# A change to a kernel

A Trainium2 kernel in raw Bass. Each change is traced through the code before it is run; then its result is given, and at the end why.

## The inputs

From the reference program:

~~~python
kernel_name = 'mk_cond_seq_d4_seqx_r4_a05c5b'
~~~

The reference program's inputs, by name, type and shape:

~~~text
x: float32 [4, 512, 512]
cond_2048: float32 [4, 512]
pos_BxS: int32 [4, 512]
mask_1x1xSxS_ff0: float32 [1, 1, 512, 512]
L0_cond_W_ada: float32 [1024, 512]
L0_cond_b_ada: float32 [1024]
L0_cond_Wq: float32 [512, 512]
L0_cond_Wkd: float32 [128, 512]
L0_cond_Wku: float32 [128, 128]
L0_cond_Wvu: float32 [128, 128]
L0_cond_Wo: float32 [512, 512]
L1_cond_ln1_w: float32 [512]
L1_cond_ln1_tw: float32 [512, 512]
L1_cond_ln2_w: float32 [512]
L1_cond_ln2_tw: float32 [512, 512]
L1_cond_Wq: float32 [512, 512]
L1_cond_Wk: float32 [64, 512]
L1_cond_Wv: float32 [64, 512]
L1_cond_Wo: float32 [512, 512]
L1_cond_Wg: float32 [2048, 512]
L1_cond_Wu: float32 [2048, 512]
L1_cond_Wd: float32 [512, 2048]
L2_cond_Wqkv: float32 [1536, 512]
L2_cond_q_bias: float32 [512]
L2_cond_v_bias: float32 [512]
L2_cond_scale_mul_log: float32 [1, 16, 1, 1]
L2_cond_Wproj: float32 [512, 512]
L2_cond_bproj: float32 [512]
L2_cond_Wada: float32 [3072, 512]
L2_cond_bada: float32 [3072]
L2_cond_Wfc1: float32 [2048, 512]
L2_cond_bfc1: float32 [2048]
L2_cond_Wfc2: float32 [512, 2048]
L2_cond_bfc2: float32 [512]
L3_cond_W1: float32 [8, 64, 256]
L3_cond_b1: float32 [8, 256]
L3_cond_W2: float32 [8, 256, 64]
L3_cond_b2: float32 [8, 64]
L3_cond_emb_W: float32 [512, 1024]
L3_cond_emb_b: float32 [1024]
L3_cond_ln_g: float32 [512]
L3_cond_ln_b: float32 [512]
L3_cond_out_W: float32 [512, 512]
L3_cond_out_b: float32 [512]
~~~

## The kernel

This version passes the check below. Parts that the changes do not touch are left out, as marked.

~~~python
from contextlib import ExitStack
from dataclasses import dataclass
import numpy as np
import concourse.bass as bass
from concourse import mybir
F32 = mybir.dt.float32
F32R = mybir.dt.float32r
I32 = mybir.dt.int32
ALU = mybir.AluOpType
ACT = mybir.ActivationFunctionType
AX_X = mybir.AxisListType.X
P = 128
B, T, D = 4, 512, 512
C = D // P
TT = T // P
HID = 2048
HC = 256
NCH = HID // HC
# ... lines 19 to 26 left out
    def pool(self, k, e, b, at): pass
# ... lines 28 to 69 left out
        for due in after(s.name, b, "reduce", 0):
# ... lines 71 to 74 left out
class Ada:
    name = "ada"
    def __init__(s, cond, w, loaded, rows, sel, mod, modb, plus, combs, first_loaded, cols_loaded, cond_loaded):
        s.cond, s.w, s.loaded, s.rows, s.sel, s.mod, s.modb = cond, w, loaded, rows, sel, mod, modb
        s.plus, s.combs = plus, combs
        s.first_loaded, s.cols_loaded, s.cond_loaded = first_loaded, cols_loaded, cond_loaded
# ... lines 81 to 86 left out
    def pe(s, k, e, b, kind, j, after):
        bank = s.tab.claim(e, s, b, kind, j, after)
        if kind == "block":
# ... lines 90 to 95 left out
            e.wait_ge(*s.loaded(j))
            for c in range(C):
                mm = e.matmul(bank[32 * c:32 * c + 32, :], s.cond[:, int(j >= 4), c, :], s.w(j)[:, c, :],
                              start=True, stop=True)
        else:
            for due in after(s.name, b, "row", j):
                e.wait_ge(*due)
            for t in range(4):
                mm = e.matmul(bank[:, B * t:B * t + B], s.rows[:, j % 2, t * P:(t + 1) * P], s.sel, start=True, stop=True)
        mm.then_inc(k.done["pe"], 1)
# ... lines 106 to 142 left out
class Woven(Step):
    def __init__(s, seq):
        s.orders = {n: [] for n in NAMES}
        s.i = {}
        for stage, b, name, kind, index in seq:
            s.orders[name].append((stage, b, kind, index))
            s.i[(stage.name, b, kind, index)] = (name, len(s.orders[name]))
        s.n = {n: len(order) for n, order in s.orders.items()}
    def waiter(s, k, at):
        past = dict.fromkeys(NAMES, 0)
        def after(name, b, kind, index):
            who, n = s.i[(name, b, kind, index)]
            if n <= past[who]:
                return []
            past[who] = n
            return [(k.done[who], at[who] + n)]
# ... lines 159 to 161 left out
        after = s.waiter(k, at)
        for stage, batch, kind, index in s.orders["pe"]:
# ... lines 164 to 166 left out
        after = s.waiter(k, at)
        for stage, batch, kind, index in s.orders["act"]:
# ... lines 169 to 171 left out
        after = s.waiter(k, at)
        for stage, batch, kind, index in s.orders["dve"]:
            stage.dve(k, e, batch, kind, index, after)
    def pool(s, k, e, b, at):
        start_wait(k, e, at, "act", "dve", "pe", "pool")
        after = s.waiter(k, at)
        for stage, batch, kind, index in s.orders["pool"]:
# ... lines 179 to 186 stand in the diff
    def beats(s, b):
        squares = [("act", "square", c) for c in range(C)]
        scales = [("dve", "scale", c) for c in range(C)]
        adds = [("pool", "vsum", i) for i in range(3)]
        tail = [adds, [], [("pe", "var", 0), ("act", "log", 0), ("act", "inverse", 0)]]
# ... lines 192 to 197 stand in the diff
                [("pe", "mean", 0)] + [op for c in range(C) for op in (("dve", "centre", c), ("act", "square", c))]] \
            + tail + [ends]
    def reader(s, kind, index):
        return ("centre", C - 1) if kind == "mean" else ("log", 0)
    def pe(s, k, e, b, kind, i, after):
        bank = s.tab.claim(e, s, b, kind, i, after)
        for due in after(s.name, b, "xsum" if kind == "mean" else "vsum", 2):
            e.wait_ge(*due)
        e.matmul(bank, k.ones[:], k.t1[:, 0, :], start=True, stop=True).then_inc(k.done["pe"], 1)
    def pool(s, k, e, b, kind, i, after):
        if kind == "xsum" and i < 2:
            if s.x_loaded and i == 0:
                e.wait_ge(*s.x_loaded(b))
            for c in (2 * i, 2 * i + 1):
                for key in s.x_ready(b, c):
                    for due in after(*key):
                        e.wait_ge(*due)
            for key in s.t_free(b):
                for due in after(*key):
                    e.wait_ge(*due)
            ins = e.tensor_tensor(k.t1[:, i, :], s.x(b, 2 * i), s.x(b, 2 * i + 1), ALU.add)
        elif kind == "vsum" and i < 2:
            for due in after(s.name, b, "square", 2 * i + 1):
                e.wait_ge(*due)
            ins = e.tensor_tensor(k.t1[:, 2 * i, :], k.t1[:, 2 * i, :], k.t1[:, 2 * i + 1, :], ALU.add)
        else:
            for due in after(s.name, b, kind, 1):
                e.wait_ge(*due)
            other = 1 if kind == "xsum" else 2
            ins = e.tensor_tensor(k.t1[:, 0, :], k.t1[:, 0, :], k.t1[:, other, :], ALU.add)
        ins.then_inc(k.done["pool"], 1)
    def act(s, k, e, b, kind, c, after):
# ... lines 230 to 242 left out
        elif kind == "log":
# ... lines 244 to 249 left out
            ins = e.activation(k.sd, s.tab.at[(s.name, b, "var", 0)], ACT.Ln, bias=s.eps, scale=1.0)
        elif kind == "inverse":
# ... lines 252 to 254 left out
            ins = e.activation(k.rstd, k.sd, ACT.Exp, scale=-0.5)
        elif kind == "shift":
            if s.func is not ACT.Identity:
                k.act_set = "silu"
            for due in after(s.name, b, "scale", c):
                e.wait_ge(*due)
# ... lines 261 to 267 stand in the diff
            for due in after(s.name, b, "centre", c):
                e.wait_ge(*due)
            ins = e.activation(s.x(b, c), s.x(b, c), ACT.Identity, bias=s.extra(b, c), scale=1.0)
        ins.then_inc(k.done["act"], 1)
    def dve(s, k, e, b, kind, c, after):
        if kind == "centre":
            for due in after(s.name, b, "mean", 0):
                e.wait_ge(*due)
            for key in s.h_free(b):
# ... lines 277 to 282 stand in the diff
            if s.rms:
                for key in s.h_free(b):
                    for due in after(*key):
# ... lines 286 to 289 left out
            for key in s.mod_ready:
# ... lines 291 to 297 left out
class Group:
    mats: object
    by: str
# ... lines 301 to 306 stand in the diff
    def beats(s, b):
        return [[("pe", "mm", g), (group.by, "put", g)] for g, group in enumerate(s.groups)]
    def reader(s, kind, g):
        return ("put", g)
# ... lines 311 to 316 stand in the diff
            for key in needs:
                for due in after(*key):
                    e.wait_ge(*due)
            mm = e.matmul(bank[:, columns], lhsT, rhs, start=start, stop=stop)
        mm.then_inc(k.done["pe"], 1)
    def put_waits(s, e, b, g, after):
        for due in after(s.name, b, "mm", g):
            e.wait_ge(*due)
        for key in s.groups[g].free(b) if s.groups[g].free else ():
            for due in after(*key):
                e.wait_ge(*due)
    def act(s, k, e, b, kind, g, after):
        s.put_waits(e, b, g, after)
        s.groups[g].put(e, b, s.tab.at[(s.name, b, "mm", g)]).then_inc(k.done["act"], 1)
    def dve(s, k, e, b, kind, g, after):
        s.put_waits(e, b, g, after)
        s.groups[g].put(e, b, s.tab.at[(s.name, b, "mm", g)]).then_inc(k.done["dve"], 1)
class SideRope:
    def __init__(s, name, tiles, ready, perm, tmp_free, loaded):
        s.name, s.tiles, s.ready, s.perm, s.tmp_free, s.loaded = name, tiles, ready, perm, tmp_free, loaded
    def beats(s, b):
        return [[("pe", "perm", g), ("dve", "sin", g), ("pool", "cos", g), ("pool", "add", g)]
                for g in range(len(s.tiles(b)))]
    def reader(s, kind, g):
        return ("sin", g)
    def pe(s, k, e, b, kind, g, after):
        bank = s.tab.claim(e, s, b, kind, g, after)
        for due in after(*s.ready(b, g)):
            e.wait_ge(*due)
        if g == 0 and b == 0:
            e.wait_ge(*s.loaded(b))
        e.matmul(bank, s.perm, s.tiles(b)[g], start=True, stop=True).then_inc(k.done["pe"], 1)
    def dve(s, k, e, b, kind, g, after):
        for due in after(s.name, b, "perm", g):
            e.wait_ge(*due)
        for key in [(s.name, b, "add", g - 2)] if g >= 2 else s.tmp_free(b):
            for due in after(*key):
                e.wait_ge(*due)
        if g == 0:
            e.wait_ge(*s.loaded(b))
        e.tensor_tensor(k.ropet[:, g % 2, :], s.tab.at[(s.name, b, "perm", g)], k.sinr[:], ALU.mult).then_inc(k.done["dve"], 1)
    def pool(s, k, e, b, kind, g, after):
        z = s.tiles(b)[g]
        if kind == "cos":
            for due in after(s.name, b, "perm", g):
                e.wait_ge(*due)
            if g == 0:
                e.wait_ge(*s.loaded(b))
            ins = e.tensor_tensor(z, z, k.cosr[:], ALU.mult)
        else:
            for due in after(s.name, b, "sin", g):
                e.wait_ge(*due)
            for due in after(s.name, b, "cos", g):
                e.wait_ge(*due)
            ins = e.tensor_tensor(z, z, k.ropet[:, g % 2, :], ALU.add)
        ins.then_inc(k.done["pool"], 1)
class SideQK:
    def __init__(s, name, z, ready):
        s.name, s.z, s.ready = name, z, ready
    def beats(s, b):
        tiles = [(w, c) for c in range(C) for w in range(2)]
        return [[("act", "square", (0, c)) for c in range(C)],
                [("pe", "sum", 0)] + [("act", "square", (1, c)) for c in range(C)], [],
                [("pe", "sum", 1), ("dve", "guard", 0), ("act", "log", 0), ("act", "inverse", 0)], []] + \
            [[("pe", "spread", wc), ("dve", "scale", wc)] for wc in tiles]
    def reader(s, kind, index):
        return ("guard", 0) if kind == "sum" else ("scale", index)
    def pe(s, k, e, b, kind, i, after):
        if kind == "sum":
# ... lines 386 to 389 left out
            for c in range(C):
                mm = e.matmul(bank[32 * c:32 * c + 32, :], k.strip[:, i, :], k.t1[:, c, :], start=i == 0, stop=i == 1)
        else:
# ... lines 393 to 396 left out
            rows = slice(32 * c, 32 * c + 32)
            mm = e.matmul(bank, k.spread[rows, w, :], k.rstd[rows, :], start=True, stop=True)
        mm.then_inc(k.done["pe"], 1)
# ... lines 400 to 434 left out
class Experts:
    def __init__(s, name, up, down, hide, y, b1, b2, loaded, x_ready, hide_free, y_free):
        s.name, s.up, s.down, s.hide, s.y, s.b1, s.b2 = name, up, down, hide, y, b1, b2
        s.loaded, s.x_ready, s.hide_free, s.y_free = loaded, x_ready, hide_free, y_free
    def beats(s, b):
        all_beats = []
        for q in range(C + 1):
            if q < C:
                all_beats += [[(name, kind, (q, t, h)) for name, kind in (("pe", "up"), ("act", "gelu"))
                               for h in range(2)] for t in range(2)]
            if q >= 1:
                all_beats.append([("pe", "down", q - 1), (("act", "dve")[q % 2], "put", q - 1)])
        return all_beats
# ... lines 448 to 452 left out
    def pe(s, k, e, b, kind, index, after):
        bank = s.tab.claim(e, s, b, kind, index, after)
        if b == 0:
            e.wait_ge(*s.loaded)
        if kind == "up":
# ... lines 458 to 460 left out
            rows = slice(64 * h, 64 * h + 64)
            mm = e.matmul(bank, s.up(q, t)[rows, :], k.xs(b, q)[rows, :], start=True, stop=True)
# ... lines 463 to 471 left out
        mm.then_inc(k.done["pe"], 1)
# ... lines 473 to 493 left out
        for due in after(s.name, b, "down", index):
            e.wait_ge(*due)
        for key in s.y_free(b):
# ... lines 497 to 500 left out
class Heads:
    def __init__(s, name, H, PT, q, kk, v, out, vhead, bias_loaded, tiles_of, q_ready, k_ready, v_ready, out_free,
                 prob_fresh=(), turned_fresh=(), k_loaded=None):
        s.name, s.H, s.PT, s.q, s.k, s.v, s.out, s.vhead = name, H, PT, q, kk, v, out, vhead
        s.bias_loaded, s.tiles_of = bias_loaded, tiles_of
        s.q_ready, s.k_ready, s.v_ready, s.out_free = q_ready, k_ready, v_ready, out_free
        s.prob_fresh, s.turned_fresh = prob_fresh, turned_fresh
        s.k_loaded, s.biased = k_loaded, bias_loaded is not None
        s.dv = D // H
        s.per = H // C
        s.units = [(c, ip, i, hl) for c in range(C) for ip in range(2) for i in (2 * ip, 2 * ip + 1)
                   for hl in range(s.per)]
        s.U = len(s.units)
        s.G = 2 * s.per
        s.first = {}
        s.released = "max" if s.biased else "exp"
# ... lines 517 to 526 left out
    def pe(s, k, e, b, kind, u, after):
# ... lines 528 to 573 left out
        mm.then_inc(k.done["pe"], 1)
# ... lines 575 to 577 left out
        for due in after(s.name, b, "turn", u):
# ... lines 579 to 584 left out
        for key in s.turned_fresh if b == 0 else ():
# ... lines 586 to 599 left out
        for key in s.prob_fresh if b == 0 else ():
# ... lines 601 to 632 left out
    def act(s, k, e, b, kind, u, after):
        if kind == "exp":
# ... lines 635 to 641 left out
            ins = e.activation(prob, prob if s.biased else k.bank(n % 4)[:, 0:s.width(u)], ACT.Exp,
                               bias=s.stat(k, k.nmax, b, u), scale=-1.0 if s.biased else 1.0,
# ... lines 644 to 656 left out
    tab.at, tab.before, read_by, sums, turns, sides = {}, {}, {}, {}, 0, 0
    for ops, side_banks in segments:
        for stage, b, name, kind, index in ops:
# ... lines 660 to 683 left out
        key = (stage.name, b, kind, index)
        if key in tab.before:
# ... lines 686 to 692 left out
    for first, last, beats in streams:
# ... lines 694 to 708 left out
    for m, count in enumerate(per):
# ... lines 710 to 763 left out
def three(wh, wl, xh, xl):
    return [(wh, xh), (wh, xl), (wl, xh)]
class Pair:
    def __init__(s, name, h, high, low, ready, free):
        s.name, s.h, s.high, s.low, s.ready, s.free = name, h, high, low, ready, free
    def beats(s, b):
        return [[("act", "high", c), ("dve", "low", c)] for c in range(C)]
    def act(s, k, e, b, kind, c, after):
        for due in after(*s.ready(b, c)):
            e.wait_ge(*due)
        for key in s.free(b):
            for due in after(*key):
                e.wait_ge(*due)
        e.activation(s.high(b, c), s.h(b, c), ACT.Copy).then_inc(k.done["act"], 1)
    def dve(s, k, e, b, kind, c, after):
        for due in after(s.name, b, "high", c):
            e.wait_ge(*due)
        for key in s.free(b):
# ... lines 782 to 787 stand in the diff
        s.name, s.gated, s.W, s.pieces, s.staged, s.loaded = name, gated, W, pieces, staged, loaded
        s.up, s.down, s.norm, s.pair = up, down, norm, pair
        s.split_free, s.tile_free, s.hidden_free = split_free, tile_free, hidden_free
        s.hbias, s.gamma = hbias, gamma
        s.ups = 2 if gated else 1
        a, z = NCH - 2, NCH - 1
        s.steps = [(0, 0), (0, 1), (1, 0), (1, 1), (0, 2), (0, 3), (1, 2), (1, 3)] + \
            [(j, q) for j in range(2, a) for q in range(B)] + \
            [(a, 0), (a, 1), (z, 0), (a, 2), (a, 3), (z, 1), (z, 2), (z, 3)]
        s.at_step = {jq: st for st, jq in enumerate(s.steps)}
        s.first = [min(s.at_step[(j, q)] for q in range(B)) for j in range(NCH)]
        s.last = [max(s.at_step[(j, q)] for q in range(B)) for j in range(NCH)]
        s.ended = [s.at_step[(z, q)] for q in range(B)]
# ... lines 801 to 830 left out
    def pe(s, k, e, b, kind, index, after):
        bank = s.tab.claim(e, s, b, kind, index, after)
        if kind == "up":
# ... lines 834 to 842 left out
            mats = [m for c in range(C) for m in
                    three(*[s.up(v, j % 2, c, w, t) for v in range(2)], s.pair.high(q, c), s.pair.low(q, c))]
        else:
# ... lines 846 to 850 left out
            mats = [mt for t in range(2) for mt in
                    three(*[s.down(v, j % 2, t, m) for v in range(2)],
                          k.hidH[:, st % 2, t, :], k.hidL[:, st % 2, t, :])]
        for i, (lhsT, rhs) in enumerate(mats):
            mm = e.matmul(bank, lhsT, rhs, start=i == 0, stop=i == len(mats) - 1)
        mm.then_inc(k.done["pe"], 1)
    def hidden_waits(s, e, b, st, after):
        for key in [(s.name, b, "down", (st - 2, C - 1))] if st >= 2 else s.hidden_free:
# ... lines 859 to 881 left out
    def dve(s, k, e, b, kind, index, after):
        if kind in ("high", "low"):
            j, p = divmod(index, len(s.pieces))
            o, w = s.pieces[p]
            high = s.W[0][j % 2][:, o:o + w]
            if kind == "high":
                e.wait_ge(*s.loaded(index))
# ... lines 889 to 911 left out
        else:
# ... lines 913 to 922 left out
            ins = e.scalar_tensor_tensor(out=k.xs(q, m), in0=s.tab.at[(s.name, b, "down", index)],
                                         scalar=1.0 if s.gamma is None else s.gamma(q, m),
                                         in1=k.xs(q, m), op0=ALU.mult, op1=ALU.add)
        ins.then_inc(k.done["dve"], 1)
class Kit:
    pass
def conditioned_stack(nc, a, out):
    ctx = ExitStack()
    with ctx:
        def sb(name, shape, dt=F32):
# ... lines 933 to 943 stand in the diff
        k.sd, k.rstd = k.Pb[:, 0, :], k.Pb[:, 1, :]
        k.ident = sb("ident", [P, P])
        k.ones = sb("ones", [P, P])
# ... lines 947 to 959 left out
        def place(name, offset, shape, dt=F32):
            with ExitStack() as scope:
                if offset:
                    scope.enter_context(nc.sbuf_tensor(f"sb_{name}_offset", [P, offset], F32))
                return scope.enter_context(nc.sbuf_tensor("sb_" + name, shape, dt))
        W = place("W", 0, [P, 8192])
        k.bias = place("bias", 8192, [P, TT, T])
# ... lines 967 to 969 left out
        PT = place("PT", 30464, [P, 2, 4, TT, 2 * P])
# ... lines 971 to 980 left out
        V2 = [place(f"V2{i}", o, [P, TT, D]) for i, o in enumerate((25600, 28416))]
        vbias = place("vbias", 27648, [P, T])
        k.spread = place("spread", 28160, [P, 2, P])
        pair_at = ((13312, 15360), (8192, 21504), (23552, 30464), (32512, 6144))
        HH = [place(f"HH{b}", pair_at[b][0], [P, C, T], F32R) for b in range(B)]
        HL = [place(f"HL{b}", pair_at[b][1], [P, C, T], F32R) for b in range(B)]
        k.hidH = place("hidH", 17408, [P, 2, 2, T], F32R)
        k.hidL = place("hidL", 19456, [P, 2, 2, T], F32R)
        tiles = place("tiles", 37632, [P, 2, T])
        k.tile = lambda t: tiles[:, t, :]
        staged1 = [place("staged10", 25600, [P, 2048]), place("staged11", 27648, [P, 1024])]
        staged2 = [place("staged20", 25600, [P, 2048]), place("staged21", 4096, [P, 2048])]
        split1 = [[place(f"Ws1{v}{i}", o, [P, 3072], F32R) for i, o in enumerate(at)]
# ... lines 994 to 999 stand in the diff
        hide = place("experts", 13312, [P, 2 * C, T])
        Y = place("Y", 0, [P, 3, C, T])
        high = lambda b, c: HH[b][:, c, :]
        low = lambda b, c: HL[b][:, c, :]
        k.work = A[:, :, :, :].rearrange("p v c t -> p (v c) t")
        k.pos = k.work[:, 6, :].bitcast(I32)
        k.done = {n: sem(n + "_done") for n in NAMES}
        l_x = [sem(f"l_x{b}") for b in range(B)]
        l_first, l_rope, l_cols, l_cond = sem("l_first"), sem("l_rope"), sem("l_cols"), sem("l_cond")
        l_ada = [sem(f"l_ada{i}") for i in range(3)]
        k.s_angle, l_wo0 = sem("s_angle"), sem("l_wo0")
        l_w = [sem(f"l_w{i}") for i in range(2)]
        l_w3 = sem("l_w3")
        l_bias = [sem(f"l_bias{i}") for i in range(2)]
        k.l_pos = sem("l_pos")
        l_vb = sem("l_vb")
# ... lines 1016 to 1022 stand in the diff
        one = lambda b: bass.ds(b, 1)
        k.xs = lambda b, c: x[:, c, one(b), :].rearrange("p o t -> p (o t)")
        modc = lambda tile: (lambda b, c: mod[:, tile + c, one(b)])
        combc = lambda i: (lambda b, c: comb[:, i, c, one(b)])
        hN = lambda b, c: k.hN[:, c, :]
        rq = lambda b, c: k.R[:, b % 2, 0, c, :]
        rk = lambda b, c: k.R[:, b % 2, 1, c, :]
        attended = lambda b, c: A[:, b % 2, c, :]
        COLS = [("L1_cond_ln1_w", 4), ("L1_cond_ln2_w", 4), ("L2_cond_q_bias", 4), ("L2_cond_bproj", 4),
                ("L2_cond_bfc1", 16), ("L2_cond_bfc2", 4), ("L3_cond_b1", 16), ("L3_cond_b2", 4),
                ("L3_cond_ln_g", 4), ("L3_cond_ln_b", 4), ("L3_cond_out_b", 4)]
        col, o = {}, 0
        for name, n in COLS:
            col[name] = cols[:, o:o + n]
            o += n
        MODB = [("L0_cond_b_ada", 0, 8), ("L2_cond_bada", 16, 24), ("L3_cond_emb_b", 40, 8)]
        def view(w, base, width, n=C):
            return w[:, base:base + n * width].rearrange("p (c m) -> p c m", c=n)
# ... lines 1041 to 1048 stand in the diff
        def wide(name):
            return col[name].unsqueeze(2).to_broadcast([P, C, B])
        combs = [(comb[:, 0], mod[:, 8:12, :], wide("L1_cond_ln1_w"), ALU.mult, [("mod", 2)]),
                 (comb[:, 1], mod[:, 12:16, :], wide("L1_cond_ln2_w"), ALU.mult, [("mod", 3)]),
# ... lines 1053 to 1056 left out
                 (comb[:, 4], comb[:, 4], mod[:, 44:48, :], ALU.add, [("comb", 5), ("mod", 11)])]
        n_cols = len(COLS) + 2
        BLOCKS = ADA * P // D
# ... lines 1060 to 1063 left out
        full, inv_root = slice(0, T), float(1 / np.sqrt(np.float32(32)))
        latent = k.t1[:, 3, :]
        def product(w, g, src, needs):
            return [(full, w[:, c, g * P:(g + 1) * P], src(c), c == 0, c == C - 1, needs(c)) for c in range(C)]
        def act_copy(dst, scale=1.0, bias=None):
            if bias is None:
                return lambda e, b, bank: e.activation(dst(b), bank, ACT.Copy, scale=scale)
            return lambda e, b, bank: e.activation(dst(b), bank, ACT.Identity, bias=bias, scale=scale)
# ... lines 1072 to 1078 left out
        LAST = 4 * NCH - 1
        scores_end = lambda name, b: [(name, b, "scores", last_unit[name])]
        values_end = lambda name, b: [(name, b, "values", 7)]
        mlp_up = lambda name, st: [(name, 0, "up", (st, 1, 1 if name == "mlp1" else 0))]
        mlp_down = lambda name, st: [(name, 0, "down", (st, C - 1))]
# ... lines 1084 to 1091 left out
        def qk_free(name):
            def keys(b):
                p = two_before(name, b)
                if name == "heads2" and not p:
                    return (mlp_up("mlp1", ended[0]), mlp_down("mlp1", LAST))[b]
                return scores_end(*p) if p else []
            return keys
        def v_free(name):
            def keys(b):
                p = two_before(name, b)
                if name == "heads2" and not p:
                    return [("mlp1", 0, "low", n) for n in (2 * NCH - 2, 2 * NCH - 1)]
                return values_end(*p) if p else []
            return keys
# ... lines 1106 to 1112 left out
        shifted = lambda name, b: (lambda c: [(name, b, "shift", c)])
# ... lines 1114 to 1120 left out
        norm0 = SideNorm("norm0", k.xs, hN, modc(0), modc(4), eps5[:, 0:1], lambda b, c: [],
                         lambda b: [("proj0", b - 1, "mm", 5)] if b else [],
                         lambda b: [("proj0", b - 1, "mm", 6)] if b else [],
                         mod_ready=[("ada", 0, "mod", 0), ("ada", 0, "mod", 1)], x_loaded=lambda b: (l_x[b], 16))
        v0 = lambda b: V01[:, b % 2, :]
        proj0 = SideLinear("proj0", [
            Group(lambda b: product(wkd, 0, hsrc, shifted("norm0", b)), "act", act_copy(lambda b: latent),
                  free=lambda b: [("norm0", b, "var", 0)], load=load0)] + [
            Group(lambda b, g=g: product(wq0, g, hsrc, shifted("norm0", b)), "act",
                  act_copy(lambda b, g=g: rq(b, g), inv_root), free=qk_free("heads0")) for g in range(C)] + [
            Group(lambda b: [(slice(j * P, (j + 1) * P), latent[:, j * P:(j + 1) * P], wvu, True, True,
                              [("proj0", b, "put", 0)]) for j in range(TT)], "dve", dve_copy(v0),
                  free=v_free("heads0"))] + [
# ... lines 1134 to 1143 left out
        norm1 = SideNorm("norm1", k.xs, hN, combc(0), None, eps6[:, 0:1], lambda b, c: [("post0", b, "put", c)],
                         lambda b: [("proj1", b - 1, "mm", 5) if b else ("proj0", B - 1, "mm", 5)],
                         lambda b: [("norm1", b - 1, "inverse", 0)] if b else [("proj0", B - 1, "mm", 6)], rms=True,
                         mod_ready=[("ada", 0, "comb", len(combs) - 1)])
        v1 = lambda b: V01[:, b % 2, 0:TT * 64]
        proj1 = SideLinear("proj1", [
            Group(lambda b: product(wk1, 0, hsrc, scaled("norm1", b)), "act", act_copy(lambda b: rk(b, 0)),
                  free=qk_free("heads1"), load=(l_w[1], 48))] + [
# ... lines 1152 to 1155 left out
                  lambda e, b, bank: e.tensor_copy(v1(b), bank[:, 0:TT * 64]), free=v_free("heads1"))])
# ... lines 1157 to 1159 left out
        heads1 = Heads("heads1", 8, PT, rq, lambda b, c: rk(b, 0), lambda b, j, h: v1(b)[:, j * 64:(j + 1) * 64], attended,
# ... lines 1161 to 1163 left out
        def beats(*parts):
            return [ops for stage, b in parts for ops in
                    ([(stage, b, *op) for op in beat] for beat in stage.beats(b))]
# ... lines 1167 to 1187 left out
        def mlp_norm(n, A, Bias, before_h, before_t, spare=(), **more):
# ... lines 1189 to 1192 left out
            free = [scores_end(heads, 2), [(f"post{n}", 2, "mm", C - 1), *spare]] + \
                [[(f"post{n}", 3, "mm", C - 1)] + values_end(heads, 3)] * 2
            pair = Pair(f"pair{n}", hN, high, low, lambda b, c: (norm.name, b, "shift" if Bias else "scale", c),
                        lambda b: free[b])
            return norm, pair
        norm1b, pair1 = mlp_norm(1, combc(1), None, [("proj1", B - 1, "mm", 5)], [("norm1", B - 1, "scale", C - 1)],
                                 rms=True)
        norm2 = SideNorm("norm2", k.xs, hN, modc(24), modc(32), eps6[:, 0:1],
                         lambda b, c: [("mlp1", 0, "add", (ended[b], c))],
# ... lines 1202 to 1223 stand in the diff
                       lambda b, c: ("qk2", b, "scale", (1, c)), lambda b: ("proj2", b, "put", 11), out_free("heads2"),
                       prob_fresh=mlp_down("mlp1", LAST), turned_fresh=mlp_down("mlp1", LAST))
        post2 = post(2, wo2, modc(16), free=lambda b, g: [("norm2", b, "extra", g)], load=(l_wo2, 16))
        sides2 = []
        for m in range(B - 1):
            side = [] if m else [[]] * 4
            side += beats((norm2, m + 1), (proj2, m + 1))
            if m:
                late = beats((post2, m - 1))
# ... lines 1233 to 1259 left out
        for layer, loads in ((1, [2, 1] * NCH), (2, [2] * NCH)):
# ... lines 1261 to 1268 left out
        def mlp(n, gated, W, staged, pieces, norm, pair, before, hbias=None, gamma=None):
# ... lines 1270 to 1273 left out
        mlp1 = mlp(1, True, split1, staged1, [(0, 2 * C * HC), (2 * C * HC, 2 * D)], norm1b, pair1,
# ... lines 1275 to 1278 left out
        def ahead(stage):
# ... lines 1280 to 1282 left out
            start = [sum(len(parts) for parts in steps[:st]) for st in range(LAST + 3)]
# ... lines 1284 to 1286 left out
        first, parts, start = ahead(mlp1)
        sides01.append(beats((norm1b, 0)) + [[]] * 4 + among(beats((post1, 2)), beats((pair1, 0)) + mlp1.split(0)) +
                       beats((norm1b, 1), (pair1, 1), (norm1b, 2)) + [[]])
        attention01 = weave(tab, [(heads0, b) for b in range(B)] + [(heads1, b) for b in range(B)], sides01,
                            closing=[[], first[0], [], first[1], first[2], first[3]])
# ... lines 1292 to 1297 stand in the diff
        first, parts, start = ahead(mlp2)
        sides2.append(beats((norm2b, 0)) + among(beats((post2, 2)), beats((pair2, 0)) + mlp2.split(0)) +
                      beats((norm2b, 1)) + [[]])
        attention2 = weave(tab, [(heads2, b) for b in range(B)], sides2, opening=qk[7:],
                           closing=[[], first[0], [], first[1]])
        hidden2 = fold(parts, (0, 2, beats((pair2, 1))), (0, 4, beats((post2, 3))), (2, 3, mlp2.split(1)),
                       (start[1], start[3], beats((norm2b, 2), (pair2, 2))),
                       (start[3], start[5], beats((norm2b, 3), (pair2, 3))))
# ... lines 1306 to 1334 left out
        def _(e):
            def done(*key):
                name, n = whole.i[key]
                e.wait_ge(k.done[name], n)
# ... lines 1339 to 1344 left out
            for n, (name, j) in enumerate(blocks):
                if n >= 3:
                    done("ada", 0, "block", n - 3)
                e.dma_start(wada[n % 3][:], rows(name)[:, :, j * D:(j + 1) * D]).then_inc(l_ada[n % 3], 16)
                for b in {0: (0,), 4: (1,), 8: (2, 3)}.get(n, ()):
                    e.dma_start(x[:, :, b, :], xrows[:, :, b, :]).then_inc(l_x[b], 16)
                if n == 5:
                    e.dma_start(k.bias[:], a["mask0"].rearrange("(i p) t -> p i t", p=P)).then_inc(l_bias[0], 16)
                    for name, _ in COLS:
                        e.dma_start(col[name], a[name]).then_inc(l_cols, 16)
                    e.dma_start(k.smul[:], a["L2_cond_scale_mul_log"]).then_inc(l_cols, 16)
                    e.dma_start(k.strip[:], a["strip"].rearrange("w p m -> p w m")).then_inc(l_cols, 16)
                if n == 9:
                    e.dma_start(wo0, rows("L0_cond_Wo")).then_inc(l_wo0, 16)
                    for dst, name in ((wk1, "L1_cond_Wk"), (wv1, "L1_cond_Wv"), (wo1, "L1_cond_Wo")):
                        e.dma_start(dst, rows(name)).then_inc(l_w[1], 16)
# ... lines 1361 to 1369 left out
            for b in range(B):
# ... lines 1371 to 1379 left out
                if b == 0:
                    e.dma_start(wq1, rows("L1_cond_Wq")).then_inc(l_wq1, 16)
            for j in range(NCH):
                if j == 0:
                    done("rope1", B - 1, "add", 4)
                else:
                    done("mlp1", 0, "low", 2 * j - 2)
                wup = staged1[0][:].rearrange("p (c w m) -> p c w m", c=C, w=2)
                for w, name in enumerate(("L1_cond_Wg", "L1_cond_Wu")):
                    e.dma_start(wup[:, :, w, :], rows(name)[:, :, j * HC:(j + 1) * HC]).then_inc(l_m[0], 16)
                if j:
# ... lines 1391 to 1411 stand in the diff
                elif j:
                    done("proj2", B - 1, "mm", 11)
                else:
                    done(*values_end("heads2", 2)[0])
                e.dma_start(staged2[j % 2][:, 0:C * HC].rearrange("p (c m) -> p c m", c=C),
                            rows("L2_cond_Wfc1")[:, :, j * HC:(j + 1) * HC]).then_inc(l_m[j % 2], 16)
                e.dma_start(staged2[j % 2][:, C * HC:C * HC + 2 * D].rearrange("p (t m) -> p t m", t=2),
                            rows("L2_cond_Wfc2")[:, 2 * j:2 * j + 2, :]).then_inc(l_m[j % 2], 16)
                if j == 3:
# ... lines 1421 to 1426 left out
                    e.dma_start(wout3[:], rows("L3_cond_out_W")).then_inc(l_w3, 16)
# ... lines 1428 to 1432 left out
        def _(e):
# ... lines 1434 to 1442 left out
            e.dma_start(wkd, rows("L0_cond_Wkd")).then_inc(l_w[0], 16)
            e.dma_start(wq0, rows("L0_cond_Wq")).then_inc(l_w[0], 16)
# ... lines 1445 to 1464 left out
def _layout(inputs):
    g = {n: np.asarray(v) for n, v in inputs.items()}
    T_ = lambda w: np.ascontiguousarray(w.T)
    column = lambda v: np.ascontiguousarray(v.reshape(-1, P).T)
    o = {"x": np.ascontiguousarray(g["x"].transpose(2, 0, 1)), "condT": T_(g["cond_2048"]),
# ... lines 1470 to 1477 stand in the diff
        o[n] = g[n]
    for n in ("L1_cond_ln1_w", "L1_cond_ln2_w", "L2_cond_q_bias", "L2_cond_bproj", "L2_cond_bfc1",
              "L2_cond_bfc2", "L3_cond_b1", "L3_cond_b2", "L3_cond_ln_g", "L3_cond_ln_b", "L3_cond_out_b",
              "L0_cond_b_ada", "L2_cond_bada", "L3_cond_emb_b"):
        o[n] = column(g[n])
    o["L2_cond_v_bias"] = g["L2_cond_v_bias"].reshape(1, D)
    o["L2_cond_scale_mul_log"] = column(np.repeat(g["L2_cond_scale_mul_log"].reshape(16), 32))
    return {n: np.ascontiguousarray(v) for n, v in o.items()}
def _constants():
    f = np.float32
# ... lines 1488 to 1521 left out
~~~

## The check

Each version is built for the chip and then run in the instruction-level simulator with its race detector on. The run must end, and the outputs must be finite and agree with the reference within bounds. A version can fail by a data race, a semaphore race, a deadlock, NaN or inf, wrong values, a read of memory that it has not written, or a refusal by the build. The simulator fills memory that was never written with NaN and refuses most reads of bytes that still belong to an earlier tile.

## Change 1, to the kernel above

~~~diff
--- before.py
+++ after.py
@@ -179,8 +179,9 @@
             stage.pool(k, e, batch, kind, index, after)
 class SideNorm:
     def __init__(s, name, x, h, A, Bias, eps, x_ready, h_free, t_free, rms=False, extra=None, func=None,
-                 mod_ready=(), x_loaded=None):
+                 mod_ready=(), x_loaded=None, high=None, low=None, high_free=()):
         s.x_loaded = x_loaded
+        s.high, s.low, s.high_free = high, low, high_free
         s.h, s.func, s.mod_ready = h, func or ACT.Identity, mod_ready
         s.name, s.x, s.A, s.Bias, s.eps, s.rms, s.extra = name, x, A, Bias, eps, rms, extra
         s.x_ready, s.h_free, s.t_free = x_ready, h_free, t_free
@@ -192,6 +193,9 @@
         if s.rms:
             return [squares] + tail + [scales]
         ends = [op for c in range(C) for op in (("dve", "scale", c), ("act", "shift", c))]
+        if s.high:
+            ends = [op for c in range(C + 1) for op in ([("dve", "scale", c), ("act", "shift", c)] if c < C else []) +
+                    ([("dve", "rest", c - 1)] if c else [])]
         if s.extra:
             ends += [("act", "extra", c) for c in range(C)]
         return [[("pool", "xsum", i) for i in range(3)], [],
@@ -261,7 +265,10 @@
             for key in s.mod_ready:
                 for due in after(*key):
                     e.wait_ge(*due)
-            ins = e.activation(s.h(b, c), s.h(b, c), s.func, bias=s.Bias(b, c), scale=1.0)
+            for key in s.high_free if b == 0 else ():
+                for due in after(*key):
+                    e.wait_ge(*due)
+            ins = e.activation(s.high(b, c) if s.high else s.h(b, c), s.h(b, c), s.func, bias=s.Bias(b, c), scale=1.0)
         else:
             for due in after(s.name, b, "xsum", 1):
                 e.wait_ge(*due)
@@ -277,6 +284,11 @@
                 for due in after(*key):
                     e.wait_ge(*due)
             ins = e.tensor_tensor(s.h(b, c), s.x(b, c), s.tab.at[(s.name, b, "mean", 0)], ALU.subtract)
+        elif kind == "rest":
+            for due in after(s.name, b, "shift", c):
+                e.wait_ge(*due)
+            ins = e.scalar_tensor_tensor(out=s.low(b, c), in0=s.h(b, c), scalar=s.Bias(b, c),
+                                         in1=s.high(b, c).bitcast(F32), op0=ALU.add, op1=ALU.subtract)
         else:
             for due in after(s.name, b, "inverse", 0):
                 e.wait_ge(*due)
@@ -301,6 +313,7 @@
     put: object
     free: object = None
     load: object = None
+    loads: object = None
 class SideLinear:
     def __init__(s, name, groups):
         s.name, s.groups = name, groups
@@ -311,6 +324,8 @@
     def pe(s, k, e, b, kind, g, after):
         group = s.groups[g]
         bank = s.tab.claim(e, s, b, kind, g, after)
+        for due in group.loads(b) if group.loads else ():
+            e.wait_ge(*due)
         if group.load and b == 0:
             e.wait_ge(*group.load)
         for columns, lhsT, rhs, start, stop, needs in group.mats(b):
@@ -782,6 +797,26 @@
             for due in after(*key):
                 e.wait_ge(*due)
         e.tensor_tensor(s.low(b, c), s.h(b, c), s.high(b, c).bitcast(F32), ALU.subtract).then_inc(k.done["dve"], 1)
+class Units:
+    def __init__(s, name, count, source, high, low, loaded, stored, first_free):
+        s.name, s.count, s.source, s.high, s.low = name, count, source, high, low
+        s.loaded, s.stored, s.first_free = loaded, stored, first_free
+    def beats(s, b):
+        return [[("pool", "high", u), ("pool", "low", u)] for u in range(s.count)]
+    def pool(s, k, e, b, kind, u, after):
+        if kind == "high":
+            e.wait_ge(s.loaded, 16 * (u + 1))
+            if u:
+                e.wait_ge(s.stored, 16 * u)
+            for key in s.first_free if u == 0 else ():
+                for due in after(*key):
+                    e.wait_ge(*due)
+            ins = e.tensor_copy(s.high, s.source)
+        else:
+            for due in after(s.name, b, "high", u):
+                e.wait_ge(*due)
+            ins = e.tensor_tensor(s.low, s.source, s.high.bitcast(F32), ALU.subtract)
+        ins.then_inc(k.done["pool"], 1)
 class Mlp:
     def __init__(s, name, gated, W, pieces, staged, loaded, up, down, norm, pair, split_free, tile_free, hidden_free,
                  hbias=None, gamma=None):
@@ -933,11 +968,14 @@
             return ctx.enter_context(nc.sbuf_tensor("sb_" + name, shape, dt))
         def sem(name):
             return ctx.enter_context(nc.semaphore(name))
+        split_units = nc.dram_tensor("split_units", (12, P, 2 * D), F32, kind="Internal").ap()
         k = Kit()
         k.act_set = None
         psum = ctx.enter_context(nc.psum_tensor("banks", [P, 8, 512], F32))
         k.bank = lambda i: psum[:, i, :]
         x = sb("x", [P, C, B, T])
+        with ExitStack() as scope:
+            hNlow = scope.enter_context(nc.sbuf_tensor("sb_hNlow", [P, C, T], F32R))
         k.hN = sb("hN", [P, C, T])
         k.t1 = sb("t1", [P, C, T])
         k.Pb = sb("Pb", [P, 2, T])
@@ -994,6 +1032,14 @@
                   for v, at in enumerate(((0, 10240), (3072, 34560)))]
         split2 = [[place(f"Ws2{v}{i}", o, [P, 2048], F32R) for i, o in enumerate(at)]
                   for v, at in enumerate(((0, 10240), (2048, 34560)))]
+        ring_at = (0, 1024, 3072, 4096)
+        ring = [place(f"ring{i}", o, [P, 2 * D]) for i, o in enumerate(ring_at)]
+        ring_parts = [[place(f"ringpart{i}{v}", o + v * D, [P, D], F32R) for v in range(2)]
+                      for i, o in enumerate(ring_at)]
+        hNhigh = [place(f"hNhigh{i}", o, [P, 2, T], F32R) for i, o in enumerate((2048, 5120))]
+        unit = place("unit", 28672, [P, D])
+        unit_pair = place("unitpair", 29184, [P, 2 * D])
+        unit_parts = [place(f"unitpart{v}", 29184 + v * D, [P, D], F32R) for v in range(2)]
         w1e = place("W1", 12288, [P, C, 2, P])
         w2e = place("W2", 36608, [P, EXP, 2, 64])
         wout3 = place("Wout", 27648, [P, C, D])
@@ -1016,7 +1062,8 @@
         l_cs = sem("l_cs")
         l_wq1 = sem("l_wq1")
         l_k = sem("l_k")
-        l_qk2, l_v2, l_wo2 = sem("l_qk2"), sem("l_v2"), sem("l_wo2")
+        l_wo2, l_unit, s_unit = sem("l_wo2"), sem("l_unit"), sem("s_unit")
+        l_ring = [sem(f"l_ring{i}") for i in range(4)]
         l_m = [sem(f"l_m{i}") for i in range(2)]
         s_zero = sem("s_zero")
         s_out = sem("s_out")
@@ -1041,8 +1088,7 @@
         wq0, wkd, wo0 = view(W, 0, D), view(W, 2048, P), view(W, 2560, D)
         wku, wvu = W[:, 4608:4736], W[:, 5120:5248]
         wq1, wk1, wv1, wo1 = view(W, 0, D), view(W, 5248, P), view(W, 5760, 64), view(W, 6144, D)
-        wq2, wk2, wo2 = view(W, 0, D), view(W, 3072, D), view(W, 6144, D)
-        wv2 = [view(W, 2048, D, 2), view(W, 5120, D, 2)]
+        wo2 = view(W, 6144, D)
         def rows(name):
             return a[name].rearrange("(c p) m -> p c m", p=P)
         hsrc = lambda c: k.hN[:, c, :]
@@ -1202,22 +1248,49 @@
                          lambda b: [("proj2", b - 1, "mm", 11) if b else ("pair1", B - 1, "low", C - 1)],
                          lambda b: [("qk2", b - 1, "sum", 1), ("qk2", b - 1, "spread", (1, C - 1))] if b else
                          [("norm1b", B - 1, "scale", C - 1)],
-                         extra=combc(5))
-        def put_v2(j):
+                         extra=combc(5), high=lambda b, c: hNhigh[c // 2][:, c % 2, :],
+                         low=lambda b, c: hNlow[:, c, :], high_free=mlp_down("mlp1", LAST - 3))
+        UNITS = 3 * C
+        units2 = Units("units2", UNITS, unit[:], unit_parts[0][:], unit_parts[1][:], l_unit, s_unit,
+                       values_end("heads1", B - 1))
+        h_parts = [lambda c: hNhigh[c // 2][:, c % 2, :], lambda c: hNlow[:, c, :]]
+        normed = lambda b, c: [("norm2", b, "shift", c), ("norm2", b, "rest", c)]
+        last_user = lambda u: u if u < 2 * C else u | 1
+        def unit_loaded(*us):
+            return lambda b: [(l_ring[(UNITS * b + u) % 4], 16 * ((UNITS * b + u) // 4 + 1)) for u in us]
+        def qk_product(b, g):
+            mats = []
+            for c in range(C):
+                w = [part[:, c * P:(c + 1) * P] for part in ring_parts[(UNITS * b + g) % 4]]
+                mats += [(*m, c) for m in three(*w, *[h(c) for h in h_parts])]
+            return [(full, wt, ht, i == 0, i == len(mats) - 1, normed(b, c)) for i, (wt, ht, c) in enumerate(mats)]
+        def v_product(b, h, jp):
+            mats = []
+            for jj in range(2):
+                o, j = slice(256 * jj, 256 * jj + 256), 2 * jp + jj
+                part = []
+                for c in range(C):
+                    n = UNITS * b + 2 * C + 2 * h + c // 2
+                    w = [p[:, (c % 2) * 256:(c % 2) * 256 + 256] for p in ring_parts[n % 4]]
+                    x = [f(c)[:, j * P:(j + 1) * P] for f in h_parts]
+                    part += [(*m, c) for m in three(*x, *w)]
+                mats += [(o, xt, wt, i == 0, i == len(part) - 1, normed(b, c)) for i, (xt, wt, c) in enumerate(part)]
+            return mats
+        def put_v2(h, jp):
             def put(e, b, bank):
-                if b == 0 and j == 0:
+                if b == 0 and h == 0 and jp == 0:
                     e.wait_ge(l_vb, 32)
-                return e.tensor_tensor(V2[b % 2][:, j, :], bank, vbias[:], ALU.add)
+                o = slice(256 * h, 256 * h + 256)
+                return e.tensor_tensor(V2[b % 2][:, 2 * jp:2 * jp + 2, o], bank.rearrange("p (j m) -> p j m", j=2),
+                                       vbias[:, o].unsqueeze(1).to_broadcast([P, 2, 256]), ALU.add)
             return put
         proj2 = SideLinear("proj2", [
-            Group(lambda b, g=g: product(wq2, g, hsrc, shifted("norm2", b)), "act",
-                  act_copy(lambda b, g=g: rq(b, g), bias=col["L2_cond_q_bias"][:, g:g + 1]), free=qk_free("heads2"),
-                  load=(l_qk2, 32)) for g in range(C)] + [
-            Group(lambda b, g=g: product(wk2, g, hsrc, shifted("norm2", b)), "act",
-                  act_copy(lambda b, g=g: rk(b, g)), free=qk_free("heads2")) for g in range(C)] + [
-            Group(lambda b, j=j: [(full, k.hN[:, c, j * P:(j + 1) * P], wv2[c // 2][:, c % 2, :], c == 0, c == C - 1,
-                                   [("norm2", b, "shift", c)]) for c in range(C)], "dve", put_v2(j),
-                  free=v_free("heads2"), load=(l_v2, 32)) for j in range(TT)])
+            Group(lambda b, g=g: qk_product(b, g), "act",
+                  act_copy(lambda b, g=g: rq(b, g), bias=col["L2_cond_q_bias"][:, g:g + 1]) if g < C else
+                  act_copy(lambda b, g=g: rk(b, g - C)), free=qk_free("heads2"), loads=unit_loaded(g))
+            for g in range(2 * C)] + [
+            Group(lambda b, h=h, jp=jp: v_product(b, h, jp), "dve", put_v2(h, jp), free=v_free("heads2"),
+                  loads=unit_loaded(2 * C + 2 * h, 2 * C + 2 * h + 1)) for h in range(2) for jp in range(2)])
         qk2 = SideQK("qk2", lambda b, w, c: (rq, rk)[w](b, c), lambda b, w, c: ("proj2", b, "put", C * w + c))
         heads2 = Heads("heads2", 16, PT, rq, rk, lambda b, j, h: V2[b % 2][:, j, 32 * h:32 * h + 32], attended,
                        lambda c, hl: 4 * c + hl, l_bias[1], lambda i: TT, lambda b, c: ("qk2", b, "scale", (0, c)),
@@ -1292,6 +1365,7 @@
         qk = beats((qk2, 0))
         hidden1 = fold(parts[:start[LAST + 1]], (0, 3, beats((post1, 3))), (2, 3, mlp1.split(1)),
                        (start[1], start[2], beats((pair1, 2))), (start[2], start[4], beats((norm1b, 3), (pair1, 3))),
+                       (start[4], start[20], beats((units2, 0))),
                        (start[LAST - 3] - 1, start[LAST - 1], beats((norm2, 0))),
                        (start[LAST - 1], start[LAST + 1], beats((proj2, 0)))) + \
             fold([qk[0], qk[1]] + parts[start[LAST + 1]:] + qk[3:7])
@@ -1391,21 +1465,36 @@
                     done("mlp1", 0, "low", 2 * j - 1)
                 e.dma_start(staged1[1][:].rearrange("p (t m) -> p t m", t=2),
                             rows("L1_cond_Wd")[:, 2 * j:2 * j + 2, :]).then_inc(l_m[1], 16)
-            wqkv = rows("L2_cond_Wqkv")
+                for u in range(3 * (j - 2), 3 * (j - 1)) if 2 <= j < 6 else ():
+                    if u == 0:
+                        done(*values_end("heads1", B - 1)[0])
+                    else:
+                        done("units2", 0, "low", u - 1)
+                        e.dma_start(split_units[u - 1], unit_pair[:]).then_inc(s_unit, 16)
+                    e.dma_start(unit[:], a["L2_units"][u]).then_inc(l_unit, 16)
+            done("units2", 0, "low", UNITS - 1)
+            e.dma_start(split_units[UNITS - 1], unit_pair[:]).then_inc(s_unit, 16)
+            def load_unit(n):
+                if n >= 4:
+                    b, u = divmod(n - 4, UNITS)
+                    done("proj2", b, "mm", last_user(u))
+                e.dma_start(ring[n % 4][:], split_units[n % UNITS]).then_inc(l_ring[n % 4], 16)
             done("mlp1", 0, "low", 2 * NCH - 1)
             e.dma_start(vbias[:], a["L2_cond_v_bias"].rearrange("o d -> (o d)").partition_broadcast(P))\
                 .then_inc(l_vb, 16)
             e.dma_start(k.spread[:], a["spread"].rearrange("w p m -> p w m")).then_inc(l_vb, 16)
             done(*mlp_up("mlp1", LAST - 3)[0])
-            e.dma_start(wq2, wqkv[:, :, 0:D]).then_inc(l_qk2, 16)
-            e.dma_start(wk2, wqkv[:, :, D:2 * D]).then_inc(l_qk2, 16)
-            done(*mlp_down("mlp1", LAST - 3)[0])
-            for h in range(2):
-                e.dma_start(wv2[h], wqkv[:, 2 * h:2 * h + 2, 2 * D:3 * D]).then_inc(l_v2, 16)
+            e.wait_ge(s_unit, 16 * UNITS)
+            for n in range(4):
+                load_unit(n)
             done(*mlp_up("mlp1", ended[1])[0])
             e.dma_start(k.bias[:], a["mask"].rearrange("(i p) t -> p i t", p=P)).then_inc(l_bias[1], 16)
+            for n in range(4, UNITS):
+                load_unit(n)
             done(*mlp_up("mlp1", ended[3])[0])
             e.dma_start(wo2, rows("L2_cond_Wproj")).then_inc(l_wo2, 16)
+            for n in range(UNITS, B * UNITS):
+                load_unit(n)
             for j in range(NCH):
                 if j >= 2:
                     done("mlp2", 0, "low", j - 2)
@@ -1470,8 +1559,12 @@
          "pos": g["pos_BxS"], "mask": np.ascontiguousarray(g["mask_1x1xSxS_ff0"][0, 0])}
     for n in ("L0_cond_W_ada", "L0_cond_Wq", "L0_cond_Wkd", "L0_cond_Wvu", "L0_cond_Wo", "L1_cond_ln1_tw",
               "L1_cond_ln2_tw", "L1_cond_Wq", "L1_cond_Wv", "L1_cond_Wo", "L1_cond_Wg", "L1_cond_Wu",
-              "L1_cond_Wd", "L2_cond_Wqkv", "L2_cond_Wproj", "L2_cond_Wada", "L2_cond_Wfc1", "L2_cond_Wfc2"):
+              "L1_cond_Wd", "L2_cond_Wproj", "L2_cond_Wada", "L2_cond_Wfc1", "L2_cond_Wfc2"):
         o[n] = T_(g[n])
+    wqkv = g["L2_cond_Wqkv"].T.reshape(C, P, 3 * D).transpose(1, 0, 2)
+    o["L2_units"] = np.stack([wqkv[:, :, u * P:(u + 1) * P].reshape(P, D) for u in range(2 * C)] +
+                             [wqkv[:, 2 * cc:2 * cc + 2, 2 * D + 256 * h:2 * D + 256 * h + 256].reshape(P, D)
+                              for h in range(2) for cc in range(2)])
     o["L0_cond_Wku"] = T_(g["L0_cond_Wku"])
     o["L1_cond_Wk"] = T_(np.concatenate([g["L1_cond_Wk"]] * 2))
     for n in ("L3_cond_emb_W", "L3_cond_W1", "L3_cond_W2", "L3_cond_out_W"):
~~~

### Trace

1. The hunks, in order.
- SideNorm gains `high`, `low`, `high_free`. Its last beat gains DVE `rest` ops one chunk late.
- ACT `shift` writes `s.high` and first waits on `high_free` when b is 0.
- DVE `rest` writes `s.low`.
- Group gains `loads`, a list of waits taken for every batch.
- A new class Units has Pool ops `high` and `low`.
- DRAM `split_units` is (12, 128, 1024). `hNlow` is a scoped allocation made just before `k.hN`.
- New overlays: `ring` at 0, 1024, 3072, 4096 (1024 wide); `hNhigh` at 2048 and 5120 (1024 wide); `unit` at 28672 (512); `unitpair` at 29184 (1024).
- Semaphores: `l_qk2`, `l_v2` go; `l_unit`, `s_unit`, four `l_ring` come.
- `wq2`, `wk2`, `wv2` go. proj2 is rewritten with 12 groups, and units2 is folded into hidden1.
- The DMA queue gets unit loads, stores and ring loads. The host layout gets `L2_units`.

2. `hNlow` against `k.hN`. The scope closes before `k.hN = sb("hN", [P, C, T])`, so both have the same start and the same 8192 bytes per partition, on the stack behaviour `place` also uses. `rest` therefore writes each element over the `s.h(b, c)` element it reads. Is ACT still reading it? `after(s.name, b, "shift", c)` orders `rest` after the ACT read. `rest` computes (h + Bias) − high, and `shift` gave high = round(h + Bias), so the pair sums to the old shifted value. For c=0 the queue holds scale 0, scale 1, rest 0; for c=3, rest 3 is last. scale c+1 touches another chunk. Its operands are SBUF [P,512], with the [P,1] scalar from `mod` that shift already reads. Closed.

3. When may `hNhigh` be written? Columns 2048–3072 and 5120–6144 are the down pieces of Ws1 slot 0 (pieces `(0, 2048)` and `(2048, 1024)`, low part at 3072). Slot 0 holds j=6 last. Steps: 8, then 16 for j=2..5, so the tail starts at 24: (6,0)=24, (6,1)=25, (7,0)=26, (6,2)=27, (6,3)=28, (7,1)=29, (7,2)=30, (7,3)=31. LAST is 31, and `mlp_down("mlp1", LAST - 3)` is step 28 with chunk C−1, the last reader. For b≥1, `centre` waits on proj2 b−1 mm 11, and scale and shift follow centre. Closed.

4. Could that ACT wait deadlock? shift sits in the last of seven norm2 beats, folded over `(start[LAST - 3] - 1, start[LAST - 1]`, so near the end of step 29. Down 28 needs the hidden tile of step 28, whose ACT work belongs to step 28. The exact lag of the downs is left out. norm2's fold range begins one part before step 28, and norm2 reads the adds of step 26, which fits a lag of about one step. PE work before down 28 would need banks that earlier ACT or DVE ops release, as far as printed lines show. No cycle follows from the printed lines.

5. Ring regions. 0–2048 and 3072–5120 are the up pieces, high and low, of slot 0. `done(*mlp_up("mlp1", LAST - 3)[0])` names the last up of step 28. The Trainium skill says matmuls complete in program order, so all earlier reads of them are over. The ring ends at 2048 and 5120, clear of hNhigh.

6. Ring counts. Load n goes to slot n%4 and raises `l_ring[n % 4]` to 16·(n//4+1); `unit_loaded` waits for exactly that. n=0: 16. n=17 (b=1, u=5): slot 1, 80. n=47: slot 3, 192. Can two loads of a slot be in flight? Load n waits on the mm of n−4, and that mm waited for load n−4. `last_user`: u=8,9 gives 9; u=10,11 gives 11; groups 8,9 (h=0) use units 8,9. Each agrees with `unit_loaded(2 * C + 2 * h, 2 * C + 2 * h + 1)`.

7. Queue order for the ring. n=0..3, then the bias after up 29, then n=4..11 behind mm 0..7 of batch 0, then up 31. mm 8 needs units 8 and 9, which wait only on mm 4 and 5. n=12 waits on mm 9. None of these mms needs `wo2` or mlp2 staging, which stand later. n=47 waits on batch 3 mm 7, in the heads2 b=2 side, before the mlp2 loop. No cycle.

8. Units semaphores. Load u is issued after low u−1, and the store of u−1 in the same branch. `high` waits l_unit ≥ 16(u+1) and s_unit ≥ 16u. u=0: 16, none. u=6: 112 and 96. u=11: 192 and 176. Store u follows low u, which follows high u's wait for store u−1, so one load and one store are in flight at a time, as the Trainium skill demands for a shared DMA semaphore. The Pool read of `s.high` in low has a wait on high u. Closed.

9. Does the DMA queue starve mlp1? Units 0–2 load at j=2, 3–5 at j=3, 6–8 at j=4, 9–11 at j=5. Unit 3 needs staged j=3, issued after the low parts of j=2; slot 0 is free after step 5. Unit 6 waits for j=3's split, free after step 7; unit 9 for j=4's, free after step 11. Twelve beats over steps 4–20 put those units near 8, 12 and 16. Each dependency lies earlier. norm1b's Pool adds for batch 3 lie before step 4, norm2's after step 27.

10. Overlap of 28672–30208. staged11 ends at 28672, spread at 28416, and PT starts at 30464. V2[1] spans 28416–30464: batch 1's put writes there. It follows a matmul that waited on a ring load, issued after `e.wait_ge(s_unit, 16 * UNITS)`, so Pool and the stores are finished. Earlier tenants there are left out; both first writers wait for heads1's last values.

11. DRAM. Reads of `split_units` come after the full 192 on `s_unit`, which the Trainium skill takes as landed. Every row 0–11 is stored, row 11 after the loop.

12. Values. QK unit u is [P, 4×128] by c, sliced `c * P`. V unit 8+2h+cc is [P, 2×256], sliced `(c % 2) * 256`; n = 8+2h+c//2 agrees. `three(*x, *w)` gives xh·wh, xh·wl, xl·wh. In `v_product` 12 matmuls finish columns 0–255 before the second `start` clears bits; the skill says data stays, so the first half survives. The put writes [P,2,256] with one PSUM input.

13. Legality of F32R. Pool and DVE write F32R outputs in SBUF. The ring is filled by an F32-to-F32 DMA, so no cast arises on the SP queue (the skill restricts casts to GpSimd). The bits are already rounded. Would the build demand a rounding producer for `ringpart`? The Trainium skill does not say; the part is a separate overlay, and this stays a risk.

14. Later tenants. staged21 (4096–6144) waits `done("proj2", B - 1, "mm", 11)`, the last of twelve groups still. The split2 waits are left out.

15. Weighing: no wait, count or index failed. The riskiest access is the ring reload under PE reads, closed by `done("proj2", b, "mm", last_user(u))`. What remains is the builder's view of F32R bytes brought by DMA, and the unseen placement of down 28. The forecast is a pass.

Verdict before the run: it passes the check (chance of passing: 76 in 100).

### Result

The version read memory that it had not written, or went out of bounds.

~~~text
RuntimeError: Attempt to read data for sbuf tensor sb_unitpair (id: 141) accessed memory that's potentially conflicting with
  - sb_unitpart0 (line 1002, 
~~~

## Trying a fix

The message refuses a read of `sb_unitpair` (id 141) because its bytes conflict with `sb_unitpart0`, to which line 1002 belongs; its list is cut there. `unitpair` and both `unitpart` tensors are separate allocations at 29184. Pool writes `high` and `low` through `unit_parts`; then `e.dma_start(split_units[u - 1], unit_pair[:])` reads the same bytes as a tensor that never wrote them. The wait on `low` orders the accesses but does not change the owner. The change's `unit_pair` and `unit_parts` placements set this off. `ring` repeats the slip in reverse: DMA writes `ring`, and matmuls read `ringpart`. A repair must give writer and reader one tensor. One F32R tensor with slices for the parts and an F32 `bitcast` at each DMA does so without a cast on the SP queue.

~~~diff
--- before.py
+++ after.py
@@ -1034,11 +1034,10 @@
                   for v, at in enumerate(((0, 10240), (2048, 34560)))]
         ring_at = (0, 1024, 3072, 4096)
-        ring = [place(f"ring{i}", o, [P, 2 * D]) for i, o in enumerate(ring_at)]
-        ring_parts = [[place(f"ringpart{i}{v}", o + v * D, [P, D], F32R) for v in range(2)]
-                      for i, o in enumerate(ring_at)]
+        ring = [place(f"ring{i}", o, [P, 2 * D], F32R) for i, o in enumerate(ring_at)]
+        ring_parts = [[r[:, v * D:(v + 1) * D] for v in range(2)] for r in ring]
         hNhigh = [place(f"hNhigh{i}", o, [P, 2, T], F32R) for i, o in enumerate((2048, 5120))]
         unit = place("unit", 28672, [P, D])
-        unit_pair = place("unitpair", 29184, [P, 2 * D])
-        unit_parts = [place(f"unitpart{v}", 29184 + v * D, [P, D], F32R) for v in range(2)]
+        unit_pair = place("unitpair", 29184, [P, 2 * D], F32R)
+        unit_parts = [unit_pair[:, v * D:(v + 1) * D] for v in range(2)]
         w1e = place("W1", 12288, [P, C, 2, P])
         w2e = place("W2", 36608, [P, EXP, 2, 64])
@@ -1252,5 +1251,5 @@
                          low=lambda b, c: hNlow[:, c, :], high_free=mlp_down("mlp1", LAST - 3))
         UNITS = 3 * C
-        units2 = Units("units2", UNITS, unit[:], unit_parts[0][:], unit_parts[1][:], l_unit, s_unit,
+        units2 = Units("units2", UNITS, unit[:], unit_parts[0], unit_parts[1], l_unit, s_unit,
                        values_end("heads1", B - 1))
         h_parts = [lambda c: hNhigh[c // 2][:, c % 2, :], lambda c: hNlow[:, c, :]]
@@ -1471,13 +1470,13 @@
                     else:
                         done("units2", 0, "low", u - 1)
-                        e.dma_start(split_units[u - 1], unit_pair[:]).then_inc(s_unit, 16)
+                        e.dma_start(split_units[u - 1], unit_pair[:].bitcast(F32)).then_inc(s_unit, 16)
                     e.dma_start(unit[:], a["L2_units"][u]).then_inc(l_unit, 16)
             done("units2", 0, "low", UNITS - 1)
-            e.dma_start(split_units[UNITS - 1], unit_pair[:]).then_inc(s_unit, 16)
+            e.dma_start(split_units[UNITS - 1], unit_pair[:].bitcast(F32)).then_inc(s_unit, 16)
             def load_unit(n):
                 if n >= 4:
                     b, u = divmod(n - 4, UNITS)
                     done("proj2", b, "mm", last_user(u))
-                e.dma_start(ring[n % 4][:], split_units[n % UNITS]).then_inc(l_ring[n % 4], 16)
+                e.dma_start(ring[n % 4][:].bitcast(F32), split_units[n % UNITS]).then_inc(l_ring[n % 4], 16)
             done("mlp1", 0, "low", 2 * NCH - 1)
             e.dma_start(vbias[:], a["L2_cond_v_bias"].rearrange("o d -> (o d)").partition_broadcast(P))\
~~~

Stores now read the tensor that Pool wrote, and matmuls read the tensor that the ring load wrote. Addresses, sizes and semaphore counts stay the same. Both DMA sides remain F32, so no cast arises. The new risk is a build rule on F32R matmul operands whose producer is an F32 DMA, now visible within one tensor. The overlay of `hNlow` on `k.hN` and the late ring waits have not been reached and could hide a second fault. A pass is more likely than not. Chance of passing: 74 in 100.

The patched version passed the check.

The run confirms that one tensor for writer and reader satisfies the check, and the build accepted F32R matmul operands filled by an F32 DMA. The patch only quiets the check: addresses, waits and data movement stay the same, and no overlap is given up. The ring hunk was not tested alone, and the patched version was not run on a chip. The try places "both `unitpart` tensors" at 29184; `29184 + v * D` puts the second at 29696.

## Why change 1 failed

The deciding rule comes from the check, which "refuses most reads of bytes that still belong to an earlier tile": for most reads, bytes must be read through the allocation that last wrote them, whatever their address. Before the change the printed split code kept to it, as Pair's `low` reads `s.high(b, c).bitcast(F32)`.

`done("units2", 0, "low", u - 1)` orders the store after both Pool writes, and the parts cover exactly the pair's 1024 columns. By the code a chip would store the right bytes.

The trace in hindsight. No step asked under which name the store reads. Step 8 closed the units on semaphore order alone, and step 10 examined only other tenants of 28672–30208, not the three new allocations sharing 29184–30208. Step 13 noted "the part is a separate overlay" but raised it only as a rounding question for the builder. The check's sentence on bytes that "still belong to an earlier tile", set against the two `place` lines for `unit_pair` and `unit_parts`, showed the refusal before the run.

Step 2 handled `hNlow` over `k.hN` soundly: each chunk is read under the name that wrote it last. The counts of steps 6 and 8 hold. Step 15's "no wait, count or index failed" is true but omits ownership.

To carry over. When a change adds allocations that overlap others, follow each read back to its last write and check that both use the same allocation. Slices and bitcasts of one tensor pass this check; most reads through a second tensor that overlaps the first, of bytes the first wrote last, do not.
